# A change to a kernel

A Trainium2 kernel in raw Bass. Each change is traced through the code before it is run; then its result is given, and at the end why.

## The inputs

The reference program's inputs, by name, type and shape:

~~~text
x: float32 [6250, 256]
src: int32 [100000]
dst: int32 [100000]
edge_weight: float32 [100000]
L0_mix_W_qk: float32 [2, 256, 256]
L0_mix_b_qk: float32 [2, 256]
L0_mix_W_v: float32 [256, 256]
L0_mix_b_v: float32 [256]
L0_mix_gamma: float32 [256]
L0_mix_beta: float32 [256]
L0_ffn_gamma: float32 [256]
L0_ffn_beta: float32 [256]
L0_ffn_Wr: float32 [256, 8]
L0_ffn_br: float32 [8]
L0_ffn_W1: float32 [8, 256, 512]
L0_ffn_b1: float32 [8, 512]
L0_ffn_W2: float32 [8, 512, 256]
L0_ffn_b2: float32 [8, 256]
~~~

## The kernel

This version passes the check below. Parts that the changes do not touch are left out, as marked.

~~~python
from contextlib import ExitStack
import concourse.bass as bass
from concourse import mybir
F32 = mybir.dt.float32
BF16 = mybir.dt.bfloat16
I32 = mybir.dt.int32
U32 = mybir.dt.uint32
ALU = mybir.AluOpType
ACT = mybir.ActivationFunctionType
AX_X = mybir.AxisListType.X
P = 128
PI = 3.141592653589793
# ... lines 13 to 16 left out
def gnn_layer(nc, x, src, dst, edge_weight, W_qk, b_qk, W_v, b_v, bn_gamma, bn_beta,
              gamma, beta, Wr, br, W1, b1, W2, b2, out):
    N, D = x.shape
    NE = src.shape[0]
    NX, _, H = W1.shape
    KB = D // P
    NT = (N + P - 1) // P
    FULL = N // P
    TAIL = N - FULL * P
# ... lines 26 to 32 left out
    G = 4
# ... lines 34 to 37 left out
    GRP = 4 * P
# ... lines 39 to 41 left out
    DM = D + 2
    SPARE = MT - (2 * N) // P
    assert EP * EL == NE and EL % BL == 0 and TAIL and D == 2 * P and H % P == 0
    ctx = ExitStack()
    with ctx:
# ... lines 47 to 61 left out
        R4 = sb("R4", [P, 8 * D + 2 * KB * GRP + 8 * DM + KB * GRP])
# ... lines 63 to 81 left out
        x2_all = x_all
# ... lines 83 to 87 left out
        ex = prep(KB, GRP)
# ... lines 89 to 125 left out
        xt = [late(4, D) for _ in range(2)]
        stg = [late(KB, GRP) for _ in range(2)]
        xf = [late(4, DM) for _ in range(2)]
        xfT = late(KB, GRP)
# ... lines 130 to 167 left out
        gamB = sb("gamB", [P, D])
        betB = sb("betB", [P, D])
# ... lines 170 to 205 left out
        tokens = sb("tokens", [P, 4])
# ... lines 207 to 223 left out
        S = {}
        for n in ("const consts edges wload prow_ld xld dve act pool pe recs_out ends_in "
# ... lines 226 to 228 left out
                  "reserve ngroups comb_pe comb_dve parts_own x2_psum stg_done x2_done "
                  "std_need std_done scl_ready z_ready xf_ready xfT_psum xfT_done lg_psum top_ready msk_ready rank_psum rank_read slot_ready "
                  "w_loaded bias_loaded pads zeros_out tiles_ready sc00 sc01 sc02 sc03 sc10 sc11 sc12 sc13 xt0 xt1 xm0 xm1 dest_ready dest_copied "
                  "xmT_psum xmT_done h_psum hpre_done hact_done hT_psum hT_done y_psum y_done ysc0 ysc1 "
                  "back0 back1 back2 back3 out0 out1 out2 out3 sum_a fin_done wexp_need wexp_done x_own r_own t_own tail_own tokens_next second_own "
# ... lines 234 to 244 left out
        def at_least(eng, s, v):
            if not isinstance(v, int) or v > 0:
                eng.wait_ge(s, v)
# ... lines 248 to 251 left out
        def over_tiles(v, nt):
            return v.rearrange("p (a d) -> p a d", a=1).broadcast_to([v.shape[0], nt, v.shape[1]])
        NG12 = FULL // 4
        xg_src = x[0:FULL * P, :].rearrange("(t p) d -> p t d", p=P)
        @block.sync
        def _(sp):
# ... lines 258 to 262 left out
            sp.dma_start(x_all[0:TAIL, FULL, :], x[FULL * P:N, :]).then_inc(S["xld"], 16)
# ... lines 264 to 266 left out
            for dstt, s in ((bq_c, b_qk[0]), (bk_c, b_qk[1]), (bng_c, bn_gamma), (bnb_c, bn_beta)):
                with nc.allow_non_contiguous_dma(reason="one column of a small vector"):
                    sp.dma_start(dstt[:, :], s.rearrange("(k p) -> p k", p=P)).then_inc(S["wload"], 16)
            for dstt, s, n in ((bvB, b_v, D), (gamB, gamma, D), (betB, beta, D), (brB, br, NX)):
                sp.dma_start(dstt[:, :], bcast_row(s, n)).then_inc(S["wload"], 16)
            sp.wait_ge(S["recs_out"], 1)
            sp.dma_start(incl_out, incl[:, :]).then_inc(S["reserve"], 16)
            with nc.allow_non_contiguous_dma(reason="four words per partition"):
                sp.dma_start(ends_d, incl.rearrange("p (c l) -> p c l", l=BL)[:, :, BL - 1]).then_inc(S["reserve"], 16)
            sp.wait_ge(S["recs_out"], 2)
            sp.dma_start(rec_d.rearrange("(p l) r -> p (l r)", p=EP), rec.rearrange("p l r -> p (l r)")).then_inc(S["reserve"], 16)
            sp.wait_ge(S["reserve"], 48)
            sp.wait_ge(S["xn_ready"], NG12 + 1)
            sp.dma_start(ends, ends_d.rearrange("a b -> (a b)").rearrange("(o n) -> o n", o=1).broadcast_to([P, NB])).then_inc(S["ends_in"], 16)
            sp.wait_ge(S["bn_ok"], 1)
            sp.wait_ge(S["recs_in"], 2 * 16 * G)
            sp.wait_ge(S["rows_in"], 3 * 16 * G)
            for e in range(NX):
                if e:
                    sp.wait_ge(S["w_loaded"], 32 * e)
                sp.dma_start(w1s[:, e], W1[e].rearrange("(k p) h -> p k h", p=P)).then_inc(S["w_loaded"], 16)
                sp.dma_start(w2s[:, e], W2[e].rearrange("(k p) d -> p k d", p=P)).then_inc(S["w_loaded"], 16)
            sp.wait_ge(S["consts"], 1)
            for t in range(SPARE):
                r = NX * STRIDE + t * P
                sp.dma_start(send_d[r:r + P, :], zrow[:, :]).then_inc(S["zeros_out"], 16)
            def load_x(q, b):
                sp.dma_start(xt[b], x[bass.ds(q * GRP, GRP), :].rearrange("(t p) d -> p t d", p=P)).then_inc(S[f"xt{b}"], 16)
            for b in range(2):
# ... lines 296 to 304 stand in the diff
            sp.dma_start(b2B, b2.rearrange("e h -> (e h)").rearrange("(o n) -> o n", o=1).broadcast_to([P, NX * D]).rearrange("p (e h) -> p e h", e=NX)).then_inc(S["bias_loaded"], 16)
            sp.wait_ge(S["tiles_ready"], 1)
            for b in range(2):
                for t in range(4):
                    sp.wait_ge(S[f"sc{b}{t}"], 32 * (NG12 // 2 + (b == 0 and t == 0)))
            sp.wait_ge(S["pads"], 16 * NX)
            sp.wait_ge(S["zeros_out"], 16 * SPARE)
            def load_tile(i, b):
                r = sp.value_load(ttab[0:1, 1, bass.ds(i, 1)], min_val=0, max_val=(NX + 1) * STRIDE - P)
                sp.dma_start(xm[b], send_d[bass.ds(r, P), :]).then_inc(S[f"xm{b}"], 16)
            for b in range(2):
                load_tile(b, b)
            with sp.Fori(1, MT // 2) as k:
                for b in range(2):
                    sp.wait_ge(S["xmT_psum"], k * 2 + (b - 1))
                    sp.wait_ge(S["dest_ready"], k * 2 + (b - 1))
                    load_tile(k * 2 + b, b)
            sp.wait_ge(S["y_psum"], MT)
            sp.wait_ge(S["ysc0"], 16 * (MT // 2))
            sp.wait_ge(S["ysc1"], 16 * (MT // 2))
            def load_back(q, b):
                for c, y in ((0, ya), (1, yc)):
                    sp.dma_start(y[b], back_d[bass.ds(q * GRP + c * N, GRP), :].rearrange("(t p) d -> p t d", p=P))\
                        .then_inc(S[f"back{b}"], 16)
            for b in range(FB):
                load_back(b, b)
            with sp.Fori(1, NG12 // FB) as k:
                for b in range(FB):
# ... lines 333 to 335 left out
            for c, y in ((0, ya), (1, yc)):
                sp.dma_start(y[0][0:TAIL, 0, :], back_d[c * N + FULL * P:c * N + N, :]).then_inc(S["back0"], 16)
        @block.gpsimd
        def _(pool):
            link = chain(pool, S["pool"])
            nc.gpsimd.memset(ones[:, :], 1.0).then_inc(S["const"], 1)
            nc.gpsimd.memset(onesb[:, :], 1.0).then_inc(S["const"], 1)
            nc.gpsimd.memset(zrow[:, 0:D], 0.0).then_inc(S["const"], 1)
            nc.gpsimd.memset(zrow[:, D:DM], 3.0 * N).then_inc(S["const"], 1)
# ... lines 345 to 352 left out
            for ap, pat, base, mult in ((col0[:, :], [[1, D]], 0, 0), (col1[:, :], [[1, P]], 1, 0),
# ... lines 354 to 356 left out
                                        (tokens[:, :], [[P, 4]], N, 1), (sought[:, :], [[CAP, G]], 0, 1)):
# ... lines 358 to 360 left out
            link(nc.gpsimd.tensor_scalar(minsub[:, :], prow[:, :], float(P - 1), None, ALU.is_ge))
            link(nc.gpsimd.tensor_scalar(maxsub[:, :], prow[:, :], 1.0, None, ALU.is_ge))
            pool.wait_ge(S["const"], 4)
# ... lines 364 to 369 left out
            def gather_blocks(k):
                pool.wait_ge(S["blk_seen"], k + 1)
                settle(pool)
                nc.gpsimd.tensor_copy(sought_in[:, :], sought[:, :])
                found_by(k, 1, TSp(found[:, 0, :], seen[:, 0, :], 0.5, NB / 2.0, ALU.mult, ALU.add))
                found_by(k, 2, TSp(found[:, 1, :], found[:, 0, :], float(NB - 1), None, ALU.min))
                nc.gpsimd.tensor_copy(idx[:, 0, :], found[:, 1, :]).then_inc(S["idx_set"], 1)
                pool.wait_ge(S["idx_set"], k * 2 + 1)
                settle(pool)
                TSp(sought[:, :], sought[:, :], float(CAP * G), None, ALU.add).then_inc(S["sought_next"], 1)
                for g in range(G):
                    nc.gpsimd.indirect_dma_start(
                        out=rows[:, g, :], out_offset=None, in_=incl_d,
                        in_offset=bass.IndirectOffsetOnAxis(ap=idx[:, 0, g:g + 1], axis=0)).then_inc(S["rows_in"], 16)
            def gather_steps(k):
                pool.wait_ge(S["pos_seen"], k + 1)
                at_least(pool, S["flds_ready"], k)
                settle(pool)
                TSp(found[:, 0, :], found[:, 1, :], float(BL), BL / 2.0, ALU.mult, ALU.add)
                found_by(k, 3, TSp(found[:, 2, :], seen[:, 1, :], 0.5, None, ALU.mult))
                found_by(k, 4, nc.gpsimd.tensor_tensor(found[:, 2, :], found[:, 2, :], found[:, 0, :], ALU.add))
                TSp(idx[:, 1, :], found[:, 2, :], float(NE - 1), None, ALU.min).then_inc(S["idx_set"], 1)
                pool.wait_ge(S["idx_set"], k * 2 + 2)
                settle(pool)
                for g in range(G):
                    nc.gpsimd.indirect_dma_start(
                        out=recs[:, g, :], out_offset=None, in_=rec_d,
                        in_offset=bass.IndirectOffsetOnAxis(ap=idx[:, 1, g:g + 1], axis=0)).then_inc(S["recs_in"], 16)
            def masks(k):
                pool.wait_ge(S["lim_ready"], k + 1)
                settle(pool)
                for g in range(G):
                    last = TSp(slotmask[:, g, :], col0[:, 0:P], fld[:, 9, g:g + 1], None, ALU.is_lt)
                last.then_inc(S["mask_own"], 1)
                pool.wait_ge(S["mask_own"], k + 1)
                nc.gpsimd.tensor_tensor(slotmask[:, :, :], slotmask[:, :, :],
                                        col1[:, :].rearrange("p (a n) -> p a n", a=1).broadcast_to([P, G, P]), ALU.mult)\
                    .then_inc(S["mask_ready"], 1)
            def join_L(k):
                pool.wait_ge(S["Lparts"], k + 1)
                nc.gpsimd.tensor_tensor(Lnext[:, :, :], Lself[:, :, :], hits[:, 0:G, :], ALU.add).then_inc(S["Lready"], 1)
            TSp = nc.gpsimd.tensor_scalar
            pool.wait_ge(S["ngroups"], 1)
            pool.wait_ge(S["reserve"], 48)
            n = pool.value_load(n_groups_i[0:1, 0:1], min_val=1, max_val=4 * NE)
            pool.wait_ge(S["xn_ready"], NG12 + 1)
            nc.gpsimd.memset(Bmat[:, :, :], 0.0)
            nc.gpsimd.memset(WK[:, :, :], 0.0)
# ... lines 418 to 427 stand in the diff
                masks(k + 1)
                gather_steps(k + 2)
                gather_blocks(k + 3)
                pool.wait_ge(S["Bparts"], k + 1)
                nc.gpsimd.tensor_tensor(Bmat[:, :, :], Bmat[:, :, :], Bself[:, :, :], ALU.add).then_inc(S["B_ready"], 1)
                join_L(k + 1)
            def scatter(q, b, nt=4, rows_=P):
                pool.wait_ge(S["slot_ready"], q + 1)
                settle(pool)
                for t in range(nt):
                    for c in range(2):
                        nc.gpsimd.indirect_dma_start(
                            out=send_d, out_offset=bass.IndirectOffsetOnAxis(ap=slot_now[b][0:rows_, c * 4 + t:c * 4 + t + 1], axis=0),
                            in_=xf[b][0:rows_, t, :], in_offset=None).then_inc(S[f"sc{b}{t}"], 16)
            with pool.Fori(0, NG12 // 2) as k:
                for b in range(2):
                    scatter(k * 2 + b, b)
            scatter(NG12, 0, 1, TAIL)
            pool.wait_ge(S["tiles_ready"], 1)
            for e in range(NX):
                nc.gpsimd.indirect_dma_start(
                    out=send_d, out_offset=bass.IndirectOffsetOnAxis(ap=padu[:, e:e + 1], axis=0),
                    in_=zrow[:, :], in_offset=None).then_inc(S["pads"], 16)
            def send_back(i, b, k):
                at_least(pool, S[f"ysc{b}"], k * 16)
                pool.wait_ge(S["dest_ready"], i + 1)
                nc.gpsimd.tensor_copy(dest_now[b][:, :], dest_u[:, bass.ds(i, 1)]).then_inc(S["dest_copied"], 1)
                pool.wait_ge(S["dest_copied"], i + 1)
                pool.wait_ge(S["y_done"], i + 2)
                settle(pool)
                nc.gpsimd.indirect_dma_start(
                    out=back_d, out_offset=bass.IndirectOffsetOnAxis(ap=dest_now[b][:, :], axis=0),
# ... lines 460 to 462 left out
            with pool.Fori(1, MT // 2) as k:
# ... lines 464 to 466 left out
        def _(act):
# ... lines 468 to 474 left out
            def search(k, gs):
                at_least(act, S["sought_next"], k)
# ... lines 477 to 481 left out
            def search_in(k, gs):
                act.wait_ge(S["rows_in"], k * (16 * G) + 16 * G)
                for g in gs:
                    last = nc.scalar.activation(rows[:, g, :], rows[:, g, :], ACT.Sign, bias=sought_in[:, g:g + 1], scale=-1.0,
                                                accum_out=seen[:, 1, g:g + 1])
                if gs[-1] == G - 1:
                    last.then_inc(S["pos_seen"], 1)
            def turned_in(q, W=GRP):
                act.wait_ge(S["xT_psum"], q + 1)
                for kb in range(KB):
                    last = nc.scalar.activation(xnT[:, kb, bass.ds(q * GRP, W)], bank[kb][:, 0:W], ACT.Copy)
                last.then_inc(S["xT_done"], 1)
            def exps(q, W=GRP):
                act.wait_ge(S["ebias_ready"], q + 1)
                at_least(act, S["exT_psum"], q)
# ... lines 497 to 501 left out
            turned_in(0)
            turned_in(1)
            exps(0)
            with act.Fori(0, NG12 - 2) as q:
                turned_in(q + 2)
                exps(q + 1)
            turned_in(NG12, TAIL)
            exps(NG12 - 1)
            exps(NG12, TAIL)
            act.wait_ge(S["ends_in"], 16)
            search(0, range(G))
            search_in(0, range(G))
            act.wait_ge(S["lamstats_ok"], 1)
            nc.scalar.activation(small[:, 4:6], small[:, 6:8], ACT.Sqrt, bias=eps).then_inc(S["act"], 1)
            act.wait_ge(S["ngroups"], 1)
            n = act.value_load(n_groups_i[0:1, 0:1], min_val=1, max_val=4 * NE)
            def apply_v(k, g):
                act.wait_ge(S["V_psum"], k * G + (g + 1))
                nc.scalar.activation(Vs[:, :], apV[:, 0:D], ACT.Copy).then_inc(S["V_done"], 1)
            def turned_L(k):
                act.wait_ge(S["LT_psum"], k + 1)
                nc.scalar.activation(LTnext[:, :, :], TB[:, :].rearrange("p (g n) -> p g n", g=G), ACT.Copy)\
                    .then_inc(S["LT_done"], 1)
            def moved_GT(k):
                act.wait_ge(S["GT_psum"], k + 1)
                for h in range(2):
                    last = nc.scalar.activation(GT[:, 2 * h:2 * h + 2, :], gb[h], ACT.Copy)
                last.then_inc(S["GT_done"], 1)
                act.wait_ge(S["ST_ready"], k + 1)
# ... lines 531 to 538 stand in the diff
                    lv, hf = s // 2, s % 2
                    hh = slice(2 * hf, 2 * hf + 2)
                    if lv < LEVELS - 1:
                        act.wait_ge(S["pw_psum"], k * (2 * (LEVELS - 1)) + (s + 1))
                        if lv == 1:
                            act.wait_ge(S["jb_psum"], k * (2 * (LEVELS - 1)) + (hf + 1))
                        w = 2 * P if lv < LEVELS - 2 else P
                        nc.scalar.activation(WK[:, hh, 0:w], pw[hf][:, :, 0:w], ACT.Copy).then_inc(S["WK_act"], 1)
                    if s == 1:
                        moved_GT(k)
                    if V_AT <= s < V_AT + 2 * G and (s - V_AT) % 2 == 0:
                        apply_v(k, (s - V_AT) // 2)
                    if s in (0, 1):
                        search_in(k + 2, (2 * s, 2 * s + 1))
                    if s in (2, 3):
                        search(k + 3, (2 * s - 4, 2 * s - 3))
                turned_L(k + 1)
            moved_GT(n)
            for g in range(G):
                apply_v(n, g)
            def stage(q, b, W=GRP):
                at_least(act, S["x2_psum"], q - 1)
                nc.scalar.activation(stg[b][:, :, 0:W], xnT[:, :, bass.ds(q * GRP, W)], ACT.Copy).then_inc(S["stg_done"], 1)
# ... lines 562 to 572 stand in the diff
                act.wait_ge(S["xfT_psum"], q + 1)
                for kb in range(KB):
                    last = nc.scalar.activation(xfT[:, kb, 0:W], bank[2 + kb][:, 0:W], ACT.Copy)
                last.then_inc(S["xfT_done"], 1)
            act.wait_ge(S["comb_dve"], 4)
# ... lines 578 to 600 stand in the diff
                act.wait_ge(S["xmT_psum"], i + 1)
                nc.scalar.activation(xmT[b], bank[b][:, 0:D], ACT.Copy).then_inc(S["xmT_done"], 1)
            def moe_gelu(i, b):
                act.wait_ge(S["hpre_done"], i + 1)
                nc.scalar.activation(hact[b], hpre[b], ACT.Gelu).then_inc(S["hact_done"], 1)
            def moe_step(i, b):
                if not isinstance(i, int) or i + 3 < MT:
                    moe_in(i + 3, 1 - b)
                if not isinstance(i, int) or 0 <= i + 2 < MT:
                    moe_gelu(i + 2, b)
            act.wait_ge(S["tiles_ready"], 1)
            for i in range(-3, 0):
                moe_step(i, i % 2)
            with act.Fori(0, MT // 2 - 2) as k:
                for b in range(2):
                    moe_step(k * 2 + b, b)
            for i in range(MT - 4, MT):
                moe_step(i, i % 2)
            def store_out(q, b):
                act.wait_ge(S["fin_done"], q + 1)
                act.dma_start(out[bass.ds(q * GRP, GRP), :].rearrange("(t p) d -> p t d", p=P), yc[b]).then_inc(S[f"out{b}"], 16)
            with act.Fori(0, NG12 // FB) as k:
                for b in range(FB):
                    store_out(k * FB + b, b)
            act.wait_ge(S["fin_done"], NG12 + 1)
            act.dma_start(out[FULL * P:N, :], yc[0][0:TAIL, 0, :]).then_inc(S["out0"], 16)
            act.wait_ge(S["out0"], 16 * (NG12 // FB + 1))
            for b in range(1, FB):
                act.wait_ge(S[f"out{b}"], 16 * (NG12 // FB))
        @block.vector
        def _(dve):
            link = chain(dve, S["dve"])
            TT, TS, STT = nc.vector.tensor_tensor, nc.vector.tensor_scalar, nc.vector.scalar_tensor_tensor
# ... lines 634 to 639 left out
            TS(g_i, i_f, float(D), None, ALU.is_ge)
            link(TS(g_j, j_f, float(D), None, ALU.is_ge))
            link(TT(incl, g_i, g_j, ALU.add))
            link(TS(cnt, incl, -1.0, 2.0, ALU.mult, ALU.add))
            TS(rec[:, :, 0], i_f, float(D - 1), None, ALU.min)
            TS(rec[:, :, 2], j_f, float(D - 1), None, ALU.min)
# ... lines 646 to 648 left out
            link(TT(rec[:, :, 1], rec[:, :, 2], rec[:, :, 0], ALU.subtract))
# ... lines 650 to 652 left out
            link(TS(incl, incl, poff[0:EP, :], None, ALU.add))
            link(TS(small[0:1, 1:2], total[0:1, :], CAP * G - 0.5, 1.0 / (CAP * G), ALU.add, ALU.mult))
            link(TS(small[0:1, 1:2], small[0:1, 1:2], 1.0, None, ALU.max))
            nc.vector.tensor_copy(n_groups_i[:, :], small[0:1, 1:2]).then_inc(S["ngroups"], 1)
            link(TT(rec[:, :, 5], incl, cnt, ALU.subtract))
            nc.vector.memset(rec[:, :, 7], 0.0).then_inc(S["recs_out"], 1)
            link(TS(turn, theta, 1.0 / (2 * PI), MAGIC, ALU.mult, ALU.add))
            link(TS(turn, turn, -MAGIC, None, ALU.add))
            for part in (TURN_HI, TURN_MID, TURN_LO):
                link(STT(theta, turn, -part, theta, ALU.mult, ALU.add))
            link(TS(theta, theta, 3.1415925, -3.1415925, ALU.min, ALU.max))
            link(STT(turn, theta, -1.0, theta, ALU.mult, ALU.max))
            link(TS(turn, turn, -1.0, PI / 2, ALU.mult, ALU.add))
# ... lines 666 to 671 left out
            link(nc.vector.bn_stats(stats[0:TAIL, FULL, :], x_all[0:TAIL, FULL, :]))
            for t in range(FULL):
                nc.vector.bn_aggr(mv[:, t, :], stats[:, t, :])
            link(nc.vector.bn_aggr(mv[0:TAIL, FULL, :], stats[0:TAIL, FULL, :]))
# ... lines 676 to 685 left out
            def norm_rows(q, b, W=GRP):
                nt, r = (W + P - 1) // P, W % P or P
                at_least(dve, S["mix_psum"], q - 2)
                for t in range(nt):
                    tt = q * 4 + t
                    last = TS(xng[b][0:r, t, :], x_all[0:r, bass.ds(tt, 1), :].rearrange("p a d -> p (a d)"),
                              rstd[0:r, bass.ds(tt, 1)], nmr[0:r, bass.ds(tt, 1)], ALU.mult, ALU.add)
                last.then_inc(S["xn_ready"], 1)
            def maxima(q, W=GRP):
# ... lines 695 to 700 left out
                at_least(dve, S["exp_done"], q)
                TT(new_m[:, :], run_m[:, :], grp_m[:, :], ALU.max).then_inc(S["dve"], 1)
                dve.wait_ge(S["dve"], n0 + 2)
                TT(dm[:, :], run_m[:, :], new_m[:, :], ALU.subtract)
                TT(ebias[:, :], bk_c[:, :], new_m[:, :], ALU.subtract).then_inc(S["dve"], 1)
                dve.wait_ge(S["dve"], n0 + 3)
                nc.vector.tensor_copy(run_m[:, :], new_m[:, :])
                TT(ebias[:, :], ebias[:, :], bk_c[:, :], ALU.subtract).then_inc(S["ebias_ready"], 1)
            def turned_exps(q, W=GRP):
# ... lines 710 to 715 left out
                TT(ssum[:, :], ssum[:, :], alpha[:, :], ALU.mult).then_inc(S["dve"], 1)
                dve.wait_ge(S["dve"], q * PERM + (base + 4))
                TT(ssum[:, :], ssum[:, :], gsum[:, :], ALU.add)
# ... lines 719 to 727 left out
            def mix_step(q, b):
                const = isinstance(q, int)
                if not const or q > 0:
                    weighted_sum(q - 1)
                turned_exps(q, TAIL if const and q == NG12 else GRP)
                if not const or q + 2 <= NG12:
                    norm_rows(q + 2, (b + 2) % 3, TAIL if const and q + 2 == NG12 else GRP)
                if not const or q + 1 <= NG12:
                    maxima(q + 1, TAIL if const and q + 1 == NG12 else GRP)
# ... lines 737 to 740 left out
            with dve.Fori(0, (NG12 - 3) // 3) as k:
# ... lines 742 to 749 left out
            for kb in range(KB):
                last = TS(Pacc[:, kb, :], Pacc[:, kb, :], rsum[:, kb:kb + 1], None, ALU.mult)
# ... lines 752 to 758 left out
            for kb in range(KB):
                last = TT(lam[:, kb, :], bank[2][:, kb * D:(kb + 1) * D], bvB[:, :], ALU.add)
# ... lines 761 to 771 left out
            link(TT(small[:, 8:10], small[:, 8:10], bng_c[:, :], ALU.mult))
            for kb in range(KB):
                last = TS(lam[:, kb, :], lam[:, kb, :], mv[:, kb, 0:1], small[:, 8 + kb:9 + kb], ALU.subtract, ALU.mult)
            link(last)
            for kb in range(KB):
                last = TS(bn[:, kb, :], lam[:, kb, :], bnb_c[:, kb:kb + 1], None, ALU.add)
# ... lines 778 to 797 left out
            def fields_a(k):
                dve.wait_ge(S["recs_in"], k * (16 * G) + 16 * G)
                r_i, r_d, r_j, r_c, r_s, r_n, r_g = [recs[:, :, i] for i in range(7)]
                sig(TT(sub, slotnum[:, :], r_n, ALU.subtract))
                after(k, FIELDS, 1)
                TS(v1, sub, minsub[:, :], None, ALU.is_ge)
                TS(lim, sub, -1.0, prow[:, :], ALU.mult, ALU.add).then_inc(S["lim_ready"], 1)
                sig(TT(isj, sub, r_g, ALU.add))
                after(k, FIELDS, 2)
                STT(v2, sub, maxsub[:, :], v1, ALU.is_le, ALU.mult)
                TS(sg, isj, 2.0, -1.0, ALU.mult, ALU.add)
                sig(TT(dj, isj, r_d, ALU.mult))
                after(k, FIELDS, 3)
                STT(valid, slotnum[:, :], total[:, :], v2, ALU.is_lt, ALU.mult)
                TT(tgt, dj, r_i, ALU.add)
                TT(oth, r_j, dj, ALU.subtract)
                sig(TT(co, r_s, sg, ALU.mult))
                after(k, FIELDS, 4)
            def fields_b(k):
                r_c = recs[:, :, 3]
                STT(tn, tgt, NOROW, valid, ALU.subtract, ALU.mult)
                TT(cs, r_c, valid, ALU.mult)
                sig(TT(co, co, valid, ALU.mult))
                after(k, FIELDS, 5)
                sig(TS(tgt, tn, NOROW, None, ALU.add))
                after(k, FIELDS, 6)
                sig(TS(slotnum[:, :], slotnum[:, :], float(CAP * G), None, ALU.add))
                nc.vector.tensor_copy(tb16, tgt).then_inc(S["flds_ready"], 1)
                after(k, FIELDS, 7)
            def find_hits(k, g):
                if g == 0:
                    dve.wait_ge(S["TB_psum"], k + 1)
                    dve.wait_ge(S["mask_ready"], k + 1)
                    at_least(dve, S["Lready"], k)
# ... lines 832 to 841 left out
            def build_L(k):
                for g in range(G):
                    TS(Lself[:, g, :], col1[:, :], posA[:, g:g + 1], cs[:, g:g + 1], ALU.is_equal, ALU.mult)
                    last = TS(hits[:, g, :], col1[:, :], posB[:, g:g + 1], co[:, g:g + 1], ALU.is_equal, ALU.mult)
# ... lines 846 to 848 left out
            def find_last(k):
                sig(nc.vector.tensor_reduce(posL, hits[:, 2 * G:3 * G, :], AX_X, ALU.max))
                after(k, LAST, 3)
                TS(lastw, posL, prow1[:, :], None, ALU.is_equal).then_inc(S["swap_ready"], 1)
# ... lines 853 to 857 left out
            def first_factor(k):
                dve.wait_ge(S["LT_done"], k + 1)
                TT(Jnext, LTnext[:, :, :], ident[:, :].rearrange("p (a n) -> p a n", a=1).broadcast_to([P, G, P]), ALU.add)\
# ... lines 861 to 867 left out
            def kept(k):
                dve.wait_ge(S["D_psum"], k + 1)
                TS(keep[:, :, :], misc[:, 0:G * KB].rearrange("p (g k) -> p g k", g=G), -1.0, 1.0, ALU.mult,
# ... lines 871 to 880 left out
            with dve.Fori(0, n) as k:
# ... lines 882 to 886 left out
                for s in range(2, 2 * LEVELS):
# ... lines 888 to 891 left out
                    TT(WK[:, 2 * hf:2 * hf + 2, 2 * P + c:3 * P], so_far, jb[hf][:, :, c:P], ALU.add).then_inc(S["WK_dve"], 1)
                    if s in (2, 3):
                        for g in (2 * s - 4, 2 * s - 3):
                            TS(Bself[:, g, :], col0[:, :], c_t[:, g:g + 1], c_cs[:, g:g + 1], ALU.is_equal, ALU.mult)
                            last = TS(Bmat[:, g, :], col0[:, :], c_o[:, g:g + 1], c_co[:, g:g + 1], ALU.is_equal, ALU.mult)
# ... lines 897 to 910 left out
                for g in range(G):
                    last = TS(STm[:, g, :], col0[:, :], c_t[:, g:g + 1], c_last[:, g:g + 1], ALU.is_equal, ALU.mult)
# ... lines 913 to 928 left out
            for i in range(3):
# ... lines 930 to 932 left out
                if i < 2:
                    pl(TT(addrow, addrow, addhi, ALU.subtract))
            TT(comb[:, :, :], comb[:, :, :], bank[1][:, :].rearrange("p (a b) -> p a b", a=KB), ALU.add)\
                .then_inc(S["comb_dve"], 1)
            nc.vector.memset(mskb[:, :, :], 0.0)
            nc.vector.memset(topd[:, :], 0.0)
            nc.vector.memset(mv2[:, :, :], 1.0)
            nc.vector.tensor_copy(base8[:, :], reg8[:, :]).then_inc(S["comb_dve"], 1)
            dve.wait_ge(S["comb_dve"], 4)
            def own(s, q, per, i):
                dve.wait_ge(S[s], q * per + i)
                settle(dve)
            def sum_rows(q, b, uses, nt=4, r=P):
                dve.wait_ge(S["x2_psum"], q + 1)
                dve.wait_ge(S[f"xt{b}"], uses * 16 + 16)
                for h in range((nt + 1) // 2):
                    m = min(2, nt - 2 * h)
                    last = TT(x2_all[0:r, bass.ds(q * 4 + 2 * h, m), :],
                              bank[h][0:r, 0:m * D].rearrange("p (t d) -> p t d", t=m), xt[b][0:r, 2 * h:2 * h + m, :], ALU.add)
                last.then_inc(S["x2_done"], 1)
                dve.wait_ge(S["x2_done"], q + 1)
                settle(dve)
                for t in range(nt):
                    last = nc.vector.bn_stats(st2[0:r, t, :], x2_all[0:r, bass.ds(q * 4 + t, 1), :].rearrange("p a d -> p (a d)"))
                last.then_inc(S["x_own"], 1)
                own("x_own", q, 3, 1)
                for t in range(nt):
                    last = nc.vector.bn_aggr(mv2[0:r, t, :], st2[0:r, t, :])
                last.then_inc(S["std_need"], 1)
            def norm_scales(q):
                dve.wait_ge(S["std_done"], q + 1)
# ... lines 964 to 976 stand in the diff
                dve.wait_ge(S["lg_psum"], q + 1)
                TT(lg[0:r, 0:nt, :], bank[4][0:r, 0:nt * NX].rearrange("p (t e) -> p t e", t=nt), over_tiles(brB[0:r, :], nt),
                   ALU.add).then_inc(S["r_own"], 1)
                own("r_own", q, 8, 1)
                for t in range(nt):
                    last = nc.vector.max(top[0:r, t, :], lg[0:r, t, :])
                last.then_inc(S["r_own"], 1)
                own("r_own", q, 8, 2)
                for t in range(nt):
                    last = nc.vector.max_index(topi[0:r, t, :], top[0:r, t, :], lg[0:r, t, :])
                last.then_inc(S["r_own"], 1)
                own("r_own", q, 8, 3)
                TT(topd[0:r, bass.ds(q * 4, nt)], top[0:r, 0:nt, 1], top[0:r, 0:nt, 0], ALU.subtract)
                nc.vector.tensor_copy(topf[0:r, 0:nt, :], topi[0:r, 0:nt, :]).then_inc(S["r_own"], 1)
                own("r_own", q, 8, 4)
                for c in range(2):
                    last = TT(oh[0:r, c * 4:c * 4 + nt, :], over_tiles(col0[0:r, 0:NX], nt),
                              topf[0:r, 0:nt, c:c + 1].broadcast_to([r, nt, NX]), ALU.is_equal)
                last.then_inc(S["r_own"], 1)
                own("r_own", q, 8, 5)
                nc.vector.tensor_copy(xf[b][0:r, 0:nt, D + 1], topf[0:r, 0:nt, 0])
                TT(mskb[0:r, 0:nt, :], oh[0:r, 0:nt, :], oh[0:r, 4:4 + nt, :], ALU.add).then_inc(S["msk_ready"], 1)
            def place_rows(q, b, nt=4, r=P):
                dve.wait_ge(S["rank_psum"], q + 1)
                TT(slot8[0:r, 0:nt, :], bank[5][0:r, 0:nt * NX].rearrange("p (t e) -> p t e", t=nt),
                   over_tiles(base8[0:r, :], nt), ALU.add).then_inc(S["r_own"], 1)
                own("r_own", q, 8, 6)
                TT(base8[:, :], bank[5][:, 4 * NX:5 * NX], base8[:, :], ALU.add)
                for c in range(2):
                    last = TT(sel[0:r, c * 4:c * 4 + nt, :], oh[0:r, c * 4:c * 4 + nt, :], slot8[0:r, 0:nt, :], ALU.mult)
                last.then_inc(S["r_own"], 1)
                own("r_own", q, 8, 7)
                for c in range(2):
                    last = nc.vector.tensor_reduce(slotf[0:r, c * 4:c * 4 + nt], sel[0:r, c * 4:c * 4 + nt, :], AX_X, ALU.add)
                last.then_inc(S["r_own"], 1)
                own("r_own", q, 8, 8)
                for c in range(2):
                    last = nc.vector.tensor_copy(slot_now[b][0:r, c * 4:c * 4 + nt], slotf[0:r, c * 4:c * 4 + nt])
                last.then_inc(S["slot_ready"], 1)
            def group_step(q, b, uses):
                n_ = (1, TAIL) if isinstance(q, int) and q + 1 == NG12 else (4, P)
                m_ = (1, TAIL) if isinstance(q, int) and q == NG12 else (4, P)
# ... lines 1019 to 1036 stand in the diff
                for b in range(2):
                    group_step(k * 2 + b, b, k + b)
            for q in range(NG12 - 2, NG12 + 1):
                group_step(q, q % 2, (q + 1) // 2)
            dve.sem_inc(S["wexp_need"], 1)
            tl = chain(dve, S["t_own"])
            tl(TS(padf[:, :], base8[:, :], prow[:, :], None, ALU.add))
            nc.vector.tensor_copy(padu[:, :], padf[:, :])
            tl(TT(ntile[:, 0, :], base8[:, :], reg8[:, :], ALU.subtract))
            tl(TS(ntile[:, 0, :], ntile[:, 0, :], 1.0 / P, 0.5 - 1.0 / (2 * P), ALU.mult, ALU.add))
            tl(TS(ntile[:, 0, :], ntile[:, 0, :], MAGIC, None, ALU.add))
            tl(TS(ntile[:, 0, :], ntile[:, 0, :], -MAGIC, None, ALU.add))
            tl(nc.vector.tensor_tensor_scan(ntile[:, 1, :], ones[:, 0:NX], ntile[:, 0, :], 0.0, ALU.mult, ALU.add))
            tl(TS(ntile[:, 2, :], ntile[:, 0, :], -float(P), float(STRIDE), ALU.mult, ALU.add))
            nc.vector.memset(tacc[:, 0, :], 0.0)
            tl(TS(tacc[:, 1, :], tnum[:, :], float(P), None, ALU.mult))
            for e in range(NX):
                tl(TS(tacc[:, 2, :], tnum[:, :], ntile[:, 1, e:e + 1], None, ALU.is_ge))
                tl(TT(tacc[:, 0, :], tacc[:, 0, :], tacc[:, 2, :], ALU.add))
                tl(STT(tacc[:, 1, :], tacc[:, 2, :], ntile[:, 2, e:e + 1], tacc[:, 1, :], ALU.mult, ALU.add))
            tl(TS(tacc[:, 0, :], tacc[:, 0, :], float(NX - 1), None, ALU.min))
            tl(nc.vector.tensor_copy(ttab[:, :, :], tacc[0:1, 0:2, :]))
            dve.sem_inc(S["tiles_ready"], 1)
            dve.wait_ge(S["wexp_done"], 1)
            tl(TS(w_a[:, :], wexp[:, :], 1.0, None, ALU.add))
            tl(nc.vector.reciprocal(w_a[:, :], w_a[:, :]))
            tl(TT(w_b[:, :], w_a[:, :], wexp[:, :], ALU.mult))
            dve.wait_ge(S["bias_loaded"], 32)
            def expert_of(i):
                return dve.value_load(ttab[0:1, 0, bass.ds(i, 1)], min_val=0, max_val=NX - 1)
            def destinations(i, b, uses):
                dve.wait_ge(S[f"xm{b}"], uses * 16 + 16)
                TS(second[:, b:b + 1], xm[b][:, D + 1:D + 2], tacc[:, 0, bass.ds(i, 1)], -float(N), ALU.is_equal,
                   ALU.mult).then_inc(S["second_own"], 1)
                dve.wait_ge(S["second_own"], i + 1)
                TT(dest_u[:, bass.ds(i, 1)], second[:, b:b + 1], xm[b][:, D:D + 1], ALU.add).then_inc(S["dest_ready"], 1)
            def hidden(i, b):
                e = expert_of(i)
                dve.wait_ge(S["h_psum"], i + 1)
                at_least(dve, S["hact_done"], i - 1)
                TT(hpre[b], bank[2 + b][:, 0:H], b1B[:, bass.ds(e, 1), :].rearrange("p a h -> p (a h)"),
# ... lines 1078 to 1081 left out
            def results(i, b, uses):
                e = expert_of(i)
                dve.wait_ge(S["y_psum"], i + 1)
                at_least(dve, S[f"ysc{b}"], uses * 16)
                TT(yb[b], bank[6 + b][:, 0:D], b2B[:, bass.ds(e, 1), :].rearrange("p a h -> p (a h)"),
                   ALU.add).then_inc(S["y_done"], 1)
            def moe_step(i, b, k):
                const = isinstance(i, int)
                if not const or i + 3 < MT:
                    destinations(i + 3, 1 - b, (i + 3) // 2 if const else k + (1 + b))
                if not const or 0 <= i + 2 < MT:
                    hidden(i + 2, b)
                if not const or 0 <= i + 1 < MT:
                    turned_hidden(i + 1, 1 - b)
                if not const or i >= 0:
# ... lines 1097 to 1100 left out
            with dve.Fori(1, MT // 2 - 2) as k:
# ... lines 1102 to 1105 left out
            def final(q, b, uses, nt=4, r=P):
                dve.wait_ge(S[f"back{b}"], uses * 32 + 32)
                for t in range(nt):
                    last = STT(ya[b][0:r, t, :], ya[b][0:r, t, :], w_a[0:r, bass.ds(q * 4 + t, 1)],
                               x2_all[0:r, bass.ds(q * 4 + t, 1), :].rearrange("p a d -> p (a d)"), ALU.mult, ALU.add)
                last.then_inc(S["sum_a"], 1)
                dve.wait_ge(S["sum_a"], q + 1)
                for t in range(nt):
                    last = STT(yc[b][0:r, t, :], yc[b][0:r, t, :], w_b[0:r, bass.ds(q * 4 + t, 1)], ya[b][0:r, t, :],
                               ALU.mult, ALU.add)
                last.then_inc(S["fin_done"], 1)
            with dve.Fori(0, NG12 // FB) as k:
                for b in range(FB):
                    final(k * FB + b, b, k)
            final(NG12, 0, NG12 // FB, 1, TAIL)
        @block.tensor
        def _(pe):
# ... lines 1123 to 1129 left out
            def turn_in(q, b, W=GRP):
# ... lines 1131 to 1136 left out
            def keys(q, W=GRP):
                pe.wait_ge(S["xT_done"], q + 1)
                at_least(pe, S["exp_done"], q)
                for db in range(KB):
                    for kb in range(KB):
                        last = mm(bank[2 + db][:, 0:W], wk[:, kb, db * P:(db + 1) * P],
                                  xnT[:, kb, bass.ds(q * GRP, W)], start=(kb == 0), stop=(kb == KB - 1))
                last.then_inc(S["keys_psum"], 1)
            def turn_exps(q, W=GRP):
# ... lines 1146 to 1151 left out
            def weigh(q, b, W=GRP):
                nt, r = (W + P - 1) // P, W % P or P
                pe.wait_ge(S["exT_done"], q + 1)
                at_least(pe, S["mix_acc"], q)
# ... lines 1156 to 1160 left out
            def mix_step(q, b):
                const = isinstance(q, int)
                turn_exps(q, TAIL if const and q == NG12 else GRP)
                if not const or q + 1 <= NG12:
                    keys(q + 1, TAIL if const and q + 1 == NG12 else GRP)
                if not const or q + 2 <= NG12:
                    turn_in(q + 2, (b + 2) % 3, TAIL if const and q + 2 == NG12 else GRP)
                weigh(q, b, TAIL if const and q == NG12 else GRP)
# ... lines 1169 to 1172 left out
            with pe.Fori(0, (NG12 - 3) // 3) as k:
# ... lines 1174 to 1243 left out
            with pe.Fori(0, n) as k:
# ... lines 1245 to 1293 left out
            def sum_pe(q, b, nt=4, r=P, halves=(0, 1)):
                for h in halves:
                    if h == 0:
                        pe.wait_ge(S["stg_done"], q + 1)
                        at_least(pe, S["x2_done"], q)
# ... lines 1299 to 1301 left out
                    mm(bank[h][0:r, 0:m * D].rearrange("p (t d) -> p t d", t=m), onesb[0:96, 0:r], over_tiles(addparts[:, :], m),
# ... lines 1303 to 1309 left out
            def router_pe(q, b, nt=4, r=P):
                pe.wait_ge(S["xf_ready"], q + 1)
                for kb in range(KB):
                    for t in range(nt):
                        last = tr(bank[2 + kb][:, t * P:t * P + r], xf[b][0:r, t, kb * P:(kb + 1) * P], ident[0:r, 0:r])
# ... lines 1315 to 1330 left out
            with pe.Fori(0, NG12 // 2 - 1) as k:
# ... lines 1332 to 1336 left out
            for q in range(NG12 - 2, NG12 + 1):
                router_pe(q, q % 2, *((4, P) if q < NG12 else (1, TAIL)))
                if q + 2 == NG12:
                    sum_pe(NG12, 0, 1, TAIL)
# ... lines 1341 to 1343 left out
            def expert_of(i):
                return pe.value_load(ttab[0:1, 0, bass.ds(i, 1)], min_val=0, max_val=NX - 1)
            def turn_x(i, b, uses):
                pe.wait_ge(S[f"xm{b}"], uses * 16 + 16)
                at_least(pe, S["xmT_done"], i - 1)
# ... lines 1349 to 1351 left out
            def first_product(i, b):
                e = expert_of(i)
                pe.wait_ge(S["xmT_done"], i + 1)
                at_least(pe, S["hpre_done"], i - 1)
                for kb in range(KB):
                    last = mm(bank[2 + b][:, 0:H], xmT[b][:, kb * P:(kb + 1) * P],
                              w1s[:, bass.ds(e, 1), kb, :].rearrange("p a h -> p (a h)"), start=(kb == 0), stop=(kb == KB - 1))
# ... lines 1359 to 1364 left out
            def second_product(i, b):
# ... lines 1366 to 1368 left out
                for kb in range(H // P):
                    last = mm(bank[6 + b][:, 0:D], hT[b][:, kb * P:(kb + 1) * P],
                              w2s[:, bass.ds(e, 1), kb, :].rearrange("p a h -> p (a h)"),
                              start=(kb == 0), stop=(kb == H // P - 1))
                last.then_inc(S["y_psum"], 1)
            def moe_step(i, b, k):
                const = isinstance(i, int)
                if not const or i + 3 < MT:
                    turn_x(i + 3, 1 - b, (i + 3) // 2 if const else k + (1 + b))
                if not const or 0 <= i + 2 < MT:
                    first_product(i + 2, b)
                if not const or 0 <= i + 1 < MT:
                    turn_hidden(i + 1, 1 - b)
                if not const or i >= 0:
# ... lines 1383 to 1385 left out
            with pe.Fori(0, MT // 2 - 2) as k:
# ... lines 1387 to 1408 left out
~~~

## The check

Each version is built for the chip and then run in the instruction-level simulator with its race detector on. The run must end, and the outputs must be finite and agree with the reference within bounds. A version can fail by a data race, a semaphore race, a deadlock, NaN or inf, wrong values, a read of memory that it has not written, or a refusal by the build. The simulator fills memory that was never written with NaN and refuses most reads of bytes that still belong to an earlier tile.

## Change 1, to the kernel above

~~~diff
--- before.py
+++ after.py
@@ -296,9 +296,9 @@
                 load_x(b, b)
             with sp.Fori(1, NG12 // 2) as k:
                 for b in range(2):
-                    sp.wait_ge(S["x2_done"], k * 2 + (b - 1))
+                    sp.wait_ge(S["xf_ready"], k * 2 + (b - 1))
                     load_x(k * 2 + b, b)
-            sp.wait_ge(S["x2_done"], NG12 - 1)
+            sp.wait_ge(S["xf_ready"], NG12 - 1)
             sp.dma_start(xt[0][0:TAIL, 0, :], x[FULL * P:N, :]).then_inc(S["xt0"], 16)
             sp.wait_ge(S["x2_psum"], NG12 + 1)
             sp.dma_start(b1B, b1.rearrange("e h -> (e h)").rearrange("(o n) -> o n", o=1).broadcast_to([P, NX * H]).rearrange("p (e h) -> p e h", e=NX)).then_inc(S["bias_loaded"], 16)
@@ -418,10 +418,10 @@
             nc.gpsimd.memset(STm[:, :, :], 0.0).then_inc(S["empty_group"], 1)
             gather_blocks(0)
             gather_steps(0)
+            gather_blocks(1)
             masks(0)
-            gather_blocks(1)
+            gather_steps(1)
             join_L(0)
-            gather_steps(1)
             gather_blocks(2)
             pool.sem_inc(S["B_ready"], 1)
             with pool.Fori(0, n) as k:
@@ -531,8 +531,8 @@
                 at_least(act, S["D_psum"], k)
                 nc.scalar.activation(STb[:, :, :], STm[:, :, :], ACT.Copy).then_inc(S["STb_ready"], 1)
             search(1, range(G))
+            search_in(1, range(G))
             turned_L(0)
-            search_in(1, range(G))
             search(2, range(G))
             with act.Fori(0, n) as k:
                 for s in range(2 * LEVELS):
@@ -562,11 +562,10 @@
             def norms(q):
                 act.wait_ge(S["std_need"], q + 1)
                 nc.scalar.activation(dev[:, :], mv2[:, :, 1], ACT.Sqrt, bias=eps_sq, scale=1.0 + EPS).then_inc(S["std_done"], 1)
-            def normed(q, b, uses, nt=4, r=P):
+            def normed(q, b, nt=4, r=P):
                 act.wait_ge(S["scl_ready"], q + 1)
                 for t in range(nt):
-                    at_least(act, S[f"sc{b}{t}"], uses * 32)
-                    last = nc.scalar.activation(xf[b][0:r, t, 0:D], x2_all[0:r, bass.ds(q * 4 + t, 1), :].rearrange("p a d -> p (a d)"),
+                    last = nc.scalar.activation(xt[b][0:r, t, :], x2_all[0:r, bass.ds(q * 4 + t, 1), :].rearrange("p a d -> p (a d)"),
                                                 ACT.Identity, bias=shift[0:r, t:t + 1], scale=scl[0:r, t:t + 1])
                 last.then_inc(S["z_ready"], 1)
             def turned_xf(q, W=GRP):
@@ -578,23 +577,21 @@
             stage(0, 0)
             stage(1, 1)
             norms(0)
-            normed(0, 0, 0)
+            normed(0, 0)
             stage(2, 0)
-            def route_step(q, b, uses):
+            def route_step(q, b):
                 const = isinstance(q, int)
                 turned_xf(q, GRP if not const or q < NG12 else TAIL)
                 if not const or q < NG12:
                     norms(q + 1)
-                    normed(q + 1, 1 - b, uses, *((1, TAIL) if const and q + 1 == NG12 else (4, P)))
+                    normed(q + 1, 1 - b, *((1, TAIL) if const and q + 1 == NG12 else (4, P)))
                 if not const or q + 3 <= NG12:
                     stage(q + 3, 1 - b, TAIL if const and q + 3 == NG12 else GRP)
-            for q in range(2):
-                route_step(q, q % 2, (q + 1) // 2)
-            with act.Fori(1, NG12 // 2 - 2) as k:
+            with act.Fori(0, NG12 // 2 - 2) as k:
                 for b in range(2):
-                    route_step(k * 2 + b, b, k + b)
+                    route_step(k * 2 + b, b)
             for q in range(NG12 - 4, NG12 + 1):
-                route_step(q, q % 2, (q + 1) // 2)
+                route_step(q, q % 2)
             act.wait_ge(S["wexp_need"], 1)
             nc.scalar.activation(wexp[:, :], topd[:, :], ACT.Exp).then_inc(S["wexp_done"], 1)
             def moe_in(i, b):
@@ -964,13 +961,15 @@
                 nc.vector.reciprocal(scl[:, :], dev[:, :]).then_inc(S["x_own"], 1)
                 own("x_own", q, 3, 2)
                 STT(shift[:, :], mv2[:, :, 0], -1.0, scl[:, :], ALU.mult, ALU.mult).then_inc(S["scl_ready"], 1)
-            def norm_out(q, b, nt=4, r=P):
-                y = xf[b][0:r, 0:nt, 0:D]
+            def norm_gain(q, b, nt=4, r=P):
                 dve.wait_ge(S["z_ready"], q + 1)
+                TT(xt[b][0:r, 0:nt, :], xt[b][0:r, 0:nt, :], over_tiles(gamB[0:r, :], nt), ALU.mult).then_inc(S["x_own"], 1)
+            def norm_out(q, b, uses, nt=4, r=P):
+                own("x_own", q, 3, 3)
+                for t in range(nt):
+                    at_least(dve, S[f"sc{b}{t}"], uses * 32)
                 nc.vector.tensor_copy(xf[b][0:r, 0:nt, D], tokens[0:r, 0:nt])
-                TT(y, y, over_tiles(gamB[0:r, :], nt), ALU.mult).then_inc(S["x_own"], 1)
-                own("x_own", q, 3, 3)
-                TT(y, y, over_tiles(betB[0:r, :], nt), ALU.add).then_inc(S["xf_ready"], 1)
+                TT(xf[b][0:r, 0:nt, 0:D], xt[b][0:r, 0:nt, :], over_tiles(betB[0:r, :], nt), ALU.add).then_inc(S["xf_ready"], 1)
                 TS(tokens[:, :], tokens[:, :], float(GRP), None, ALU.add).then_inc(S["tokens_next"], 1)
                 dve.wait_ge(S["tokens_next"], q + 1)
             def choose(q, b, nt=4, r=P):
@@ -1019,18 +1018,20 @@
                 more = not isinstance(q, int) or q < NG12
                 if more:
                     sum_rows(q + 1, 1 - b, uses, *n_)
+                    norm_scales(q + 1)
                 if m_[0] < 4:
                     nc.vector.memset(mskb[:, :, :], 0.0).then_inc(S["tail_own"], 1)
                     dve.wait_ge(S["tail_own"], 1)
                 choose(q, b, *m_)
                 if more:
-                    norm_scales(q + 1)
+                    norm_gain(q + 1, 1 - b, *n_)
                 place_rows(q, b, *m_)
                 if more:
-                    norm_out(q + 1, 1 - b, *n_)
+                    norm_out(q + 1, 1 - b, uses, *n_)
             sum_rows(0, 0, 0)
             norm_scales(0)
-            norm_out(0, 0)
+            norm_gain(0, 0)
+            norm_out(0, 0, 0)
             for q in range(2):
                 group_step(q, q % 2, (q + 1) // 2)
             with dve.Fori(1, NG12 // 2 - 1) as k:
~~~

### Trace

1. Hunks in order.
 - Sync: `xt` reloads wait on `xf_ready`, not `x2_done`.
 - Pool prologue: `gather_blocks(1)` moves ahead of `masks(0)`, and `gather_steps(1)` ahead of `join_L(0)`.
 - Scalar prologue: `search_in(1)` moves ahead of `turned_L(0)`.
 - Scalar `normed`: drops the `sc{b}{t}` wait and writes `xt[b]`, not `xf[b]`.
 - Scalar `route_step`: loses `uses`; its loop starts at 0.
 - Vector: `norm_out` is split into `norm_gain` (in place on `xt`) and `norm_out` (waits `sc`, writes `xf`).
 - Vector `group_step`: `norm_scales(q+1)` precedes `choose(q)`; `norm_gain` sits between `choose` and `place_rows`.

2. Reloads of `xt`. Group g goes to `xt[g%2]` and waits for `xf_ready >= g-1`.
 - g=2 waits for 1, so group 0 is finished; g=3 waits for 2.
 - The tail g=NG12 waits for NG12-1, so group NG12-2, the last user of `xt[0]`, is finished.
 - The increment sits on `TT(xf..., xt..., betB, ALU.add)`, the last reader of `xt`. Behind it Vector has waited on `x_own` for the gain, `z_ready` for the Scalar write, and `xt{b}` for the load.
 - Every access is therefore ordered before the reload.
 - Can it starve? `sum_rows(g)` needs load g, which needs `norm_out(g-2)`. That ran in `group_step(g-3)`, or in the prologue for g=2. No cycle.

3. Pool prologue counters. `idx_set` is 1 after `gather_blocks(0)`, 2 after `gather_steps(0)`, 3 after blocks(1), 4 after steps(1), 5 after blocks(2).
 - The waits `k*2 + 1` and `k*2 + 2` match, because blocks and steps still alternate. The same holds for `found_by` 1..4 and for `found[:, 1, :]`, which steps(k) reads from blocks(k).
 - `masks` waits for its own work on `mask_own` only.

4. Do the prologues of Pool and Scalar deadlock?
 - blocks(1) needs `blk_seen >= 2`, from `search(1)`, which needs only `sought_next >= 1` from blocks(0).
 - masks(0) needs `lim_ready >= 1`, from `fields_a(0)`, fed by steps(0).
 - steps(1) needs `pos_seen >= 2`. `search_in(1)` gives it and now stands before `turned_L(0)`, so it does not depend on `join_L(0)`. With the old Scalar order this would have been a cycle: `turned_L(0)` waits for `LT_psum`, which needs the joined L.
 - steps(1) also needs `flds_ready >= 1`, from `fields_b(0)`, which the printed function computes without the mask or L.
 - join_L(0) then serves `turned_L(0)`, then `search(2)`, then blocks(2). The chain closes. Vector's prologue lines are left out, but it needs `mask_ready` before it can build L(0), and masks(0) precedes steps(1).

5. Data in those moves.
 - `search_in(1)` overwrites `seen[:, 1]`, which steps(0) read. It waits for `rows_in >= 2*16*G`, and blocks(1) issues those gathers after steps(0).
 - blocks(2) overwrites `sought_in` after `blk_seen >= 3`, that is after `search(2)`, which follows `search_in(1)` on Scalar.
 - steps(1) overwrites `recs` behind `flds_ready >= 1`, as before.

6. Scalar `normed` into `xt`. Could it write before `sum_rows` has read `xt`? `sum_rows` waits for `x2_done >= q+1`, then comes `std_need`, `std_done`, and `scl_ready` on the `STT`. Scalar waits for `scl_ready >= q+1`. The load is ordered through Vector's `xt{b}` wait. Shape: `xt[b][0:r, t, :]` is D wide, matching the x2 row. SBUF to SBUF is legal.

7. Scalar loop. `Fori(0, NG12//2-2)` covers q=0..NG12-5 for even NG12, and the tail list covers NG12-4..NG12. `normed(q+1, 1-b)` uses the right parity. Nothing reads `uses` there now.

8. Vector `x_own`, three increments per group: 1 from `bn_stats`, 2 from the reciprocal, 3 from `norm_gain`. All for group q+1 occur in that order in `group_step(q)`, and `own(..., 3)` comes in `norm_out`. The `r_own` increments in between use another semaphore. Correct.

9. New blocking in `group_step(q)`: `norm_scales(q+1)` waits for `std_done >= q+2` before `choose(q)`.
 - Scalar gives it after `turned_xf(q)`, which needs Tensor's transposes of group q and so `xf_ready >= q+1`, already done.
 - Tensor must first have left `rank_pe(q-1)`, which needs `msk_ready` of q-1, also done.
 - If part of `sum_pe(q+2)` stands in between, it needs `x2_done >= q+2`, which `sum_rows(q+1)` has just given, and `stg_done >= q+3`, from `stage(q+2)` in `route_step(q-1)`. That stage precedes `turned_xf(q)`. No cycle; the exact interleaving on Tensor is left out.
 - `norm_gain(q+1)` waits for `z_ready >= q+2`, and Scalar now needs only `scl_ready`. It closes.

10. Overwriting `xf[1-b]` in `norm_out(q+1)`. Its earlier readers are the scatters and transposes of group q-1.
 - Scatter: `uses=(q+1)//2`. q=0 gives 0; q=1 gives 1, so `sc0t >= 32` for group 0; in the loop q=2k+b gives k+b. Two DMAs of 16 each make 32, the full total, as the Trainium skill's DMA page requires of completion counts. The next increments need a later `slot_ready` from this same Vector stream.
 - The tail waits on t=0 only and writes t=0 only.
 - Transposes: `choose(q-1)` waited for `lg_psum >= q`, after them in Tensor order.
 - Starvation: scatter(q-1) needs `slot_ready >= q`, from `place_rows(q-1)`, already past.
 - `slot_now[b]` in `place_rows(q)` is covered by the `sc` wait in `norm_out(q)`.

11. `scl` and `shift` are rewritten by `norm_scales(q+1)`. Scalar's readers of group q ended before `z_ready >= q+1`, which `norm_gain(q)` waited for in the previous step. `mv2` is covered the same way.

12. `tokens`. The copy `tensor_copy(xf..., tokens)` used to have an `own` wait between it and `TS(tokens...)`; now only a `TT` stands between. Is this write after read exposed? Vector is a strict FIFO and both touch the same lanes from the start. The Trainium skill's Vector page warns of a same-engine read after write; for a write after a read it gives no hazard and says the next op starts only as the pipe drains, with an exception for unheld instructions. The copy has read its four columns long before a `TT` of 4*D elements is through. How strictly the detector judges such a pair is unprinted, so a small risk remains. The next reader of `tokens` is behind `tokens_next`.

13. Aliasing. `b1B` is loaded at `x2_psum >= NG12+1`, when `xt` is now still live. Old code at that moment also had `xt[0]` unread by `sum_rows(NG12)`, but `xt[1]` was free. Where `b1B` lies is left out. `R4` is sized exactly as `xt`, `stg`, `xf` and `xfT`: 8D + 2·KB·GRP + 8DM + KB·GRP, with no alias shown.

14. Arithmetic: z, times gamma, plus beta. Columns D and D+1 still come from Vector before `slot_ready`. Values are unchanged.

15. Weighing: no cycle, miscount or unordered cross-engine access appears. The riskiest new access is the Vector write of `xf[b]`, closed by `at_least(dve, S[f"sc{b}{t}"], uses * 32)`; the Scalar write into `xt` is closed by `scl_ready`. What remains is the `tokens` pair and an unseen alias of `xt[1]`, both possible data races. The forecast is a pass.

Verdict before the run: it passes the check (chance of passing: 80 in 100).

### Result

The version failed with a data race.

~~~text
RaceCondition: Single-core race (core 0)
WRITE(tokens) without proper synchronization with prior op READ(tokens) which is DVE instruction #2303, but this WRITE is only synchronized with DVE instructions through #2300.
Prior Instruction I-2874 : DVE TensorCopy wait:S[s_sc00]>=192 out=[dt.float32@R4_set+4352:[[7184, 106], [258, 1]]] in=[dt.float32@tokens_set:[[4, 106], [1, 1]]] 
Current Instruction I-2876 : DVE TensorScalarPtr out=[dt.float32@tokens_set:[[4, 128], [1, 4]]] in=[dt.float32@tokens_set:[[4, 128], [1, 4]], 512] op0=AluOpType.add reverse0=False op1=AluOpType.bypass reverse1=False apply_transpose=False is_tensor_scalar_addr=False is_scalar_tensor_tensor=False is_tensor_tensor_scan=False negate_second_output=False  update:S[s_tokens_next]++1
~~~

## Trying a fix

Step 12 named this pair. TensorCopy #2303 reads `tokens` in the 106-partition tail group; TensorScalarPtr I-2876 writes it, synchronized only through #2300. A repair can put a Vector completion wait between them. `xf_ready` on the intervening `TT` supplies it, as the `x_own` wait once did.

~~~diff
--- before.py
+++ after.py
@@ -971,4 +971,6 @@
                 nc.vector.tensor_copy(xf[b][0:r, 0:nt, D], tokens[0:r, 0:nt])
                 TT(xf[b][0:r, 0:nt, 0:D], xt[b][0:r, 0:nt, :], over_tiles(betB[0:r, :], nt), ALU.add).then_inc(S["xf_ready"], 1)
+                dve.wait_ge(S["xf_ready"], q + 1)
+                settle(dve)
                 TS(tokens[:, :], tokens[:, :], float(GRP), None, ALU.add).then_inc(S["tokens_next"], 1)
                 dve.wait_ge(S["tokens_next"], q + 1)
~~~

The `TT` that raises `xf_ready` follows the copy on the in-order Vector queue, so waiting for its q + 1 orders the `tokens` write after the read. There is one increment per group, already issued, so neither a miscount nor a deadlock arises. The same form, wait then `settle(dve)`, stands in `sum_rows`. What remains is a later race hidden by this one, such as an unseen alias of `xt[1]` with `b1B`. Chance of passing: 88 in 100.

The patched version passed the check.

The run confirms that a completion wait between the copy and the `TS` clears the race and that nothing behind it fails; it did not go onto a chip. The patch cures the fault in all groups and keeps every part of the change. It makes the `TS` wait for the `TT` too, although only the copy has to be finished. Whether `settle(dve)` was needed is not shown.

## Why change 1 failed

The rule that decides the case is the message's own: a write must be synchronized with the earlier read of its bytes, also when both stand on Vector. Before the change the gain `TT` followed the copy, and `own("x_own", q, 3, 3)` waited for that `TT`, which covered the copy too. The split put this wait ahead of the copy.

Full groups have the same order and ran before the tail without a report, so the message shows the rule at work only on the tail's pair. Why it names the tail is not printed; likely it is the one group where the copy's pattern differs from the write's.

On a chip harm is unlikely (not run). The Trainium skill's VectorE page measures stale same-engine reads after writes, removed by one intervening op. The pair here is the reverse, with a `TT` between, on a strict FIFO.

The trace in hindsight. Step 12 went wrong. It found the pair and noted that the old `own` wait was gone, then closed it on timing: "The copy has read its four columns long before a `TT` of 4*D elements is through." That argues about the chip, while the check includes a race detector, and the kernel shows the discipline expected: `own`, `link` and `tokens_next` waits stand between dependent Vector instructions.

Listing the waits between `tensor_copy(xf[b][0:r, 0:nt, D], tokens[0:r, 0:nt])` and `TS(tokens[:, :], ...)` gives none; in the text before the change it gives `own("x_own", q, 3, 3)`. Step 12's figures also miss the reported tail, where the copy reads one column and the `TT` covers D elements.

Step 8 counted `x_own` correctly but did not ask what the moved wait used to cover. Step 15 kept the pair as a possible data race, yet forecast a pass. Its other worry, an unseen alias of `xt[1]`, is untouched by the patched version, and no race was reported there.

To carry over. When a split or reordering moves a same-engine completion wait ahead of an instruction, list every earlier read that wait covered and check that a later write to those bytes still has a wait behind that read; elapsed work between them does not satisfy this race detector.
